# A change to a kernel

A Trainium2 kernel in raw Bass. Each change is traced through the code before it is run; then its result is given, and at the end why.

## The inputs

The reference program's inputs, by name, type and shape:

~~~text
L0_attn_hidden: float32 [4, 512, 256]
L0_attn_time_decay: float32 [256]
L0_attn_time_first: float32 [256]
L0_attn_time_mix_key: float32 [1, 1, 256]
L0_attn_time_mix_value: float32 [1, 1, 256]
L0_attn_time_mix_receptance: float32 [1, 1, 256]
L0_attn_Wk: float32 [256, 256]
L0_attn_Wv: float32 [256, 256]
L0_attn_Wr: float32 [256, 256]
L0_attn_Wo: float32 [256, 256]
L0_ffn_w_router: float32 [16, 256]
L0_ffn_w_gate: float32 [16, 256, 256]
L0_ffn_w_up: float32 [16, 256, 256]
L0_ffn_w_down: float32 [16, 256, 256]
~~~

## The kernel

This version passes the check below. Parts that the changes do not touch are left out, as marked.

~~~python
import concourse.bass as bass
from concourse import mybir
from contextlib import ExitStack
BATCH, SEQ, D = 4, 512, 256
E, TOPK = 16, 4
P = 128
C = D // P
TOK = BATCH * SEQ
T = TOK // P
TB = SEQ // P
ROWS = TOK * TOPK
OUTER = 4
# ... lines 13 to 15 left out
NP = NEED + 2 * BLOCKS
NT = 2 * NP
# ... lines 18 to 21 left out
def rwkv_times_moe(nc, x_in, vec_in, wkT_in, wvT_in, wrT_in, woT_in, wrouT_in, wg_in, wu_in, wd_in, out):
    f32, i32 = mybir.dt.float32, mybir.dt.int32
    f16 = mybir.dt.float16
    ALU = mybir.AluOpType
    ACT = mybir.ActivationFunctionType
    X = mybir.AxisListType.X
# ... lines 28 to 35 left out
    with ctx:
        def sb(name, shape, dt=f32):
            return ctx.enter_context(nc.sbuf_tensor(name, shape, dt))
        def sem(name):
            return ctx.enter_context(nc.semaphore(name))
        wbig = sb("wbig", [P, 3 * C * E * D])
        wgu = wbig[:, 0:2 * C * E * D].rearrange("p (e c n) -> p e c n", c=C, e=E)
        wdn = wbig[:, 2 * C * E * D:].rearrange("p (c e n) -> p c e n", c=C, e=E)
        kT = sb("kT", [P, C, TOK])
        vT = sb("vT", [P, C, TOK])
        rT = sb("rT", [P, C, TOK])
        woT = sb("woT", [P, C, D])
        ident = sb("ident", [P, P])
        vec = sb("vec", [P, 5 * C])
        decay = sb("decay", [P, C])
        tok_idx = sb("tok_idx", [P, NT + 2], i32)
        dst_idx = sb("dst_idx", [P, NT], i32)
        tile_expert = sb("tile_expert", [1, NT], i32)
        used = sb("used", [1, 4], i32)
        slot_done = sb("slot_done", [1, 2 * (TOPK - 1)], i32)
# ... lines 56 to 77 stand in the diff
        hT = carve(2 * 2 * D).rearrange("p (b j c t) -> p b j c t", b=2, j=2, c=C)
        ysb = carve(2 * 2 * D).rearrange("p (b j n) -> p b j n", b=2, j=2)
        mrun = carve(SEQ + 1)
# ... lines 81 to 83 left out
        ta = carve(SEQ)
        tb = carve(SEQ)
        xg_late = carve(2 * 2 * D).rearrange("p (b j n) -> p b j n", b=2, j=2)
# ... lines 87 to 100 stand in the diff
                return v
            names = "abc"[:len(shape)]
            return v.rearrange(f"p ({' '.join(names)}) -> p {' '.join(names)}", **dict(zip(names, shape)))
        stats = scratch(T, 6)
        mv = scratch(T, 2)
        veps, rstd, nbias = (scratch(T) for _ in range(3))
# ... lines 107 to 142 stand in the diff
        xre = [kT[:, n % C, (n // C) * SEQ:(n // C + 1) * SEQ].rearrange("p (t n) -> p t n", n=D) for n in range(T // 2)]
        ps = ctx.enter_context(nc.psum_tensor("ps", [P, 8, 512], f32))
        B_XT, B_G, B_HT, B_Y, B_R = 0, 1, 5, 6, 7
        XN_BANK = [(B_XT, B_Y), (B_HT, B_G + 3)]
# ... lines 147 to 173 stand in the diff
        ended_ready, ended_psum, experts_ready = sem("ended_ready"), sem("ended_psum"), sem("experts_ready")
        index_ready, dst_ready = sem("index_ready"), sem("dst_ready")
        pool_turn = sem("pool_turn")
        gi_ready, si_ready, ei_ready = sem("gi_ready"), sem("si_ready"), sem("ei_ready")
        xg_in = [sem(f"xg_in{i}") for i in range(XG)]
        y_out = [sem(f"y_out{i}") for i in range(2)]
        xt_psum, xt_ready = sem("xt_psum"), sem("xt_ready")
        gu_psum, sg_ready, h_ready = sem("gu_psum"), sem("sg_ready"), sem("h_ready")
        ht_psum, ht_ready = sem("ht_psum"), sem("ht_ready")
        y_psum, y_ready = sem("y_psum"), sem("y_ready")
        args_ready, exps_ready = sem("args_ready"), sem("exps_ready")
        wkv_ready = sem("wkv_ready")
        dve_step, pool_step = sem("dve_step"), sem("pool_step")
        y_in = [sem(f"y_in{i}") for i in range(TOPK - 1)]
        y_last_in = [sem(f"y_last_in{i}") for i in range(T // 2)]
        xre_in = sem("xre_in")
        acc_ready, silu_ready, s_psum, ffn_times_s, res_ready = (
            sem("acc_ready"), sem("silu_ready"), sem("s_psum"), sem("ffn_times_s"), sem("res_ready"))
        out_stored = sem("out_stored")
        def wait(eng, s, value):
            if not isinstance(value, int) or value > 0:
                eng.wait_ge(s, value)
# ... lines 196 to 205 left out
        def _(sp):
            for b in range(BATCH):
                sp.dma_start(x_sb[:, b * TB:(b + 1) * TB, :], x_v[:, b]).then_inc(x_in_s[b], 16)
            sp.dma_start(woT[:, :, :], woT_in.rearrange("(c p) n -> p c n", p=P)).then_inc(wo_in, 16)
            for b in range(BATCH):
                sp.wait_ge(xn_ready[b], 1)
                sp.dma_start(xn_v[:, b], x_sb[:, b * TB:(b + 1) * TB, :]).then_inc(xn_stored, 16)
            for half, src in ((0, wg_in), (1, wu_in)):
                for c in range(C):
# ... lines 215 to 229 stand in the diff
                    sp.dma_start(xre[n], out_order(x_in)[:, 2 * n:2 * n + 2, :]).then_inc(xre_in, 16)
            for b in range(BATCH - 1):
# ... lines 232 to 236 left out
            for s in range(TOPK - 1):
                if s == TOPK - 2:
                    reload(BATCH - 1)
                for par in range(2):
                    sp.wait_ge(y_out[par], counts[2 * s + par])
                sp.dma_start(y4[:, :, s, :], y_v[:, :, s, :]).then_inc(y_in[s], 16)
            sp.wait_ge(y_psum, pairs)
            for i in range(2):
                sp.wait_ge(y_out[i], scattered)
            for n in range(T // 2):
                sp.dma_start(y4[:, 2 * n:2 * n + 2, TOPK - 1, :], y_v[:, 2 * n:2 * n + 2, TOPK - 1, :]).then_inc(y_last_in[n], 16)
            for n in range(T // 2):
                sp.wait_ge(res_ready, n + 1)
                sp.dma_start(out_v[:, 2 * n:2 * n + 2, :], acc[:, 2 * n:2 * n + 2, :]).then_inc(out_stored, 16)
            sp.wait_ge(out_stored, 16 * (T // 2))
        @block.gpsimd
        def _(pool):
            done = [0]
            def link(ins):
                done[0] += 1
                ins.then_inc(pool_step, 1)
                pool.wait_ge(pool_step, done[0])
            link(pool.memset(ident[:, :], 0.0))
            pool.affine_select(out=ident[:, :], in_=ident[:, :], compare_op=ALU.not_equal, fill=1.0,
                               base=0, pattern=[[-1, P]], channel_multiplier=1).then_inc(consts, 1)
            pool.memset(mhalf, -0.5).then_inc(consts, 1)
            link(pool.memset(keep, 1.0))
# ... lines 264 to 273 stand in the diff
                          allow_small_or_imprecise_dtypes=True).then_inc(consts, 1)
            pool.wait_ge(consts, N_CONSTS)
            for b in range(BATCH):
                t = slice(b * TB, (b + 1) * TB)
# ... lines 278 to 321 stand in the diff
                    pool.sem_inc(pool_turn, 1)
            def gather_indices(o, half):
                for b in range(XG):
                    if half == 1:
                        wait_alone(xg_in[b], 32 * (2 * o))
                    else:
# ... lines 328 to 334 stand in the diff
                        wait_alone(y_out[par], 16 * (PAIRS * o) if half == 1 else 16 * (PAIRS * o - PAIRS // 2))
                pool.tensor_copy(s_idx[:, PAIRS * half:PAIRS * (half + 1)],
                                 dst_idx[:, bass.ds(2 * PAIRS * o + PAIRS * half, PAIRS)]).then_inc(si_ready, 1)
                wait_alone(si_ready, 2 * o + half + 1)
            def gather(i, par, idx, n):
                wait_alone(xt_psum, i - XG + 1)
                for j in range(2):
                    pool.indirect_dma_start(out=xg[par][:, j, :], out_offset=None, in_=xn_rows,
                                            in_offset=bass.IndirectOffsetOnAxis(ap=idx[:, n + j:n + j + 1], axis=0)
                                            ).then_inc(xg_in[par], 16)
# ... lines 345 to 351 left out
            def step(o):
                for u in range(PAIRS):
                    i = o * PAIRS + u
                    if u == 2:
                        gather_indices(o, 1)
                    if u == 6:
# ... lines 358 to 364 stand in the diff
                        scatter_indices(o, 0)
                    if u == 7:
                        scatter_indices(o, 1)
                    if u >= LAG:
# ... lines 369 to 375 stand in the diff
            gather(NEED, NEED % XG, tok_idx, 2 * NEED)
            scatter(NEED - LAG, 0, dst_idx, 2 * (NEED - LAG))
# ... lines 378 to 382 left out
            pool.tensor_copy(e_idx[:, :], dst_idx[:, bass.ds(2 * last, 2 * (LAG - 1))]).then_inc(ei_ready, 1)
# ... lines 384 to 388 left out
            for n in BACK:
                tt = slice(2 * n, 2 * n + 2)
                pool.wait_ge(scaled_ready, n - BACK[0] + 1)
                add(n, y4[:, tt, 0, :], y4[:, tt, 1, :], half_ready)
            for n in BACK:
                tt = slice(2 * n, 2 * n + 2)
# ... lines 395 to 402 left out
        def _(act):
            for dst, src in ((vec[:, :], vec_in), (wrou[:, :, :], wrouT_in.rearrange("(c p) n -> p c n", p=P))):
                act.dma_start(dst, src).then_inc(route_in, 16)
            for w, src in enumerate((wkT_in, wvT_in, wrT_in)):
                act.dma_start(wT[w], src.rearrange("(c p) n -> p c n", p=P)).then_inc(proj_in, 16)
# ... lines 408 to 437 stand in the diff
                        n = (b * 3 + w) * C + c
                        act.wait_ge(proj_psum, n + 1)
                        dst = (kT, vT, rT)[w][:, c, b * SEQ:(b + 1) * SEQ]
                        src = ps[:, B_G + n % 4, :]
                        if w == 2 and n < 3 * C:
                            act.wait_ge(xn_stored, 16 * BATCH)
                        if w == 2:
# ... lines 445 to 452 stand in the diff
                nc.scalar.copy(xTg[:, par].rearrange("p j c t -> p (j c t)"), ps[:, B_XT, :]).then_inc(xt_ready, 1)
            def silu(i, par):
                act.wait_ge(gu_psum, i + 1)
                wait(act, h_ready, i - 1)
                nc.scalar.activation(sg[:, par], ps[:, B_G + 2 * par:B_G + 2 * par + 2, 0:D], ACT.Silu).then_inc(sg_ready, 1)
            def evac_y(i, par, before):
                act.wait_ge(y_psum, i + 1)
                wait(act, y_out[par], 16 * before)
                nc.scalar.copy(ysb[:, par].rearrange("p j n -> p (j n)"), ps[:, B_Y, :]).then_inc(y_ready, 1)
# ... lines 462 to 493 left out
            for n in range(T // 2):
                act.wait_ge(acc_ready, n + 1)
                tt = slice(2 * n, 2 * n + 2)
                nc.scalar.activation(acc[:, tt, :], acc[:, tt, :], ACT.Silu).then_inc(silu_ready, 1)
        @block.tensor
        def _(pe):
            def product(dst, lhsT, rhs):
                for c in range(C):
# ... lines 502 to 552 stand in the diff
            placed = [0]
            def place_rows(tiles):
                for t in range(placed[0], placed[0] + tiles):
                    pe.wait_ge(ohA_ready, t + 1)
                    pe.wait_ge(ohB_ready, t + 1)
                    for s in range(TOPK):
                        ins = nc.tensor.matmul(table[1 - s // 2], ohB[:, t % RING, s], ohA[:, t % RING, s],
# ... lines 560 to 570 stand in the diff
                wait(pe, xt_ready, i)
                for j in range(2):
# ... lines 573 to 579 left out
            def transpose_h(i, par):
                pe.wait_ge(h_ready, i + 1)
                wait(pe, ht_ready, i)
# ... lines 583 to 596 left out
            def pair(i, u, first=None):
# ... lines 598 to 602 left out
                wait(pe, h_ready, i - 1)
# ... lines 604 to 606 left out
                else:
                    before = experts_of(i - 1)
                    transpose_h(i - 1, 1 - par)
                gate_up(par, 1, now[1]).then_inc(gu_psum, 1)
                if not first:
                    down(i - 1, 1 - par, before)
            def step(o):
# ... lines 614 to 620 stand in the diff
            transpose_x(0, 0)
            pe.wait_ge(wgu_in, 16 * 4)
            pe.wait_ge(proj_out, BATCH * 3 * C)
# ... lines 624 to 633 left out
            pe.wait_ge(wkv_ready, C * BATCH)
# ... lines 635 to 647 left out
        def _(dve):
            V = nc.vector
            base, done = [0], [0]
            def link(ins):
                done[0] += 1
                ins.then_inc(dve_step, 1)
                dve.wait_ge(dve_step, base[0] + done[0])
# ... lines 655 to 660 stand in the diff
                    for t in range(b * TB, (b + 1) * TB):
                        ins = V.bn_stats(stats[:, t, :], x_sb[:, t, :])
# ... lines 663 to 666 left out
                if 0 < b <= 2:
# ... lines 668 to 670 left out
                    V.scalar_tensor_tensor(out=nbias[:, t], in0=mv[:, t, 0], scalar=-1.0, in1=rstd[:, t],
                                           op0=ALU.mult, op1=ALU.mult).then_inc(nbias_ready, 1)
            for b in (2, 3):
                dve.wait_ge(var_ready, b + 1)
                dve.wait_ge(rstd_ready, b + 1)
# ... lines 676 to 739 stand in the diff
                link(V.reciprocal(rinv, rsum))
                V.tensor_tensor(eq4, by_slot(slot), srow.unsqueeze(1).unsqueeze(3).to_broadcast([P, T, TOPK, E]), ALU.is_equal)
# ... lines 742 to 747 left out
                link(V.tensor_tensor(late4, eq4, by_slot(coef), ALU.mult))
                V.tensor_reduce(coef4[:, :, :], late4, X, ALU.add).then_inc(weights_ready, 1)
# ... lines 750 to 758 stand in the diff
                V.tensor_scalar(used[:, 1:2], used[:, 2:3], 1 - LAG, None, ALU.add)
                V.tensor_scalar(used[:, 3:4], used[:, 2:3], 4, None, ALU.logical_shift_left).then_inc(slots_known, 1)
# ... lines 761 to 763 left out
                    V.tensor_scalar(slot_done.rearrange("p (s a) -> p a s", a=2)[:, par, :], endp[:, par, :], 5, None,
                                    ALU.logical_shift_left).then_inc(slots_known, 1)
# ... lines 766 to 784 stand in the diff
                    ins = V.tensor_scalar(ohB[:, t % RING, s], iota16, prow[:, t, s:s + 1], val[:, 1 - s % 2, t:t + 1],
                                          ALU.is_equal, ALU.mult)
                ins.then_inc(ohA_ready, 1)
            dve.wait_ge(oh_used, T)
            V.memset(tok_idx[:, NT:], 0)
# ... lines 790 to 807 stand in the diff
                V.tensor_copy(hT[:, par].rearrange("p j c t -> p (j c t)"), ps[:, B_HT, :]).then_inc(ht_ready, 1)
            def hidden(i, par):
                dve.wait_ge(sg_ready, i + 1)
                wait(dve, ht_psum, i - 1)
                V.tensor_tensor(hid[:, par], sg[:, par], ps[:, B_G + 2 * par:B_G + 2 * par + 2, D:2 * D], ALU.mult).then_inc(h_ready, 1)
# ... lines 813 to 896 left out
            def gated(n):
                tt = slice(2 * n, 2 * n + 2)
# ... lines 899 to 931 left out
~~~

## The check

Each version is built for the chip and then run in the instruction-level simulator with its race detector on. The run must end, and the outputs must be finite and agree with the reference within bounds. A version can fail by a data race, a semaphore race, a deadlock, NaN or inf, wrong values, a read of memory that it has not written, or a refusal by the build. The simulator fills memory that was never written with NaN and refuses most reads of bytes that still belong to an earlier tile. The race detector takes semaphore waits and drains, with what follows from them, as order. Queue order serves between TensorE's matmuls and transposes, except in the row-tile case below; on another engine it does not order a compute instruction's write after an earlier compute instruction's read, whatever the distance. It also counts as data races, when nothing orders them, two engines on one PSUM bank and 32-partition quadrant, reads included; two matmuls from different row tiles of one tiling mode into one bank and quadrant; and two Pool instructions in which different Q7 cores both read or both write the same 16 partitions, the cores being counted from each operand's start partition. A wait on an engine's compute instruction covers its earlier compute instructions. Most reads of SBUF or PSUM bytes last written under another tensor's name are refused, padding included.

## Change 1, to the kernel above

~~~diff
--- before.py
+++ after.py
@@ -56,22 +56,21 @@
         coef4 = sb("coef4", [P, T, TOPK])
         XG = 4
         LAG = 6
-        xg_own = sb("xg", [P, 2, 2, D])
         g_idx = sb("g_idx", [P, 2 * PAIRS], i32)
         s_idx = sb("s_idx", [P, 2 * PAIRS], i32)
         e_idx = sb("e_idx", [P, 2 * (LAG - 1)], i32)
         XNT = C * BATCH * (SEQ + 1)
         MIXN = C * SEQ
-        arena = sb("arena", [P, XNT + 5 * MIXN + 3 * C * D])
+        arena = sb("arena", [P, XNT + 6 * MIXN + 3 * C * D])
         at = [0]
         def carve(n):
             at[0] += n
             return arena[:, at[0] - n:at[0]]
         xnT = carve(XNT).rearrange("p (c b s) -> p c b s", c=C, b=BATCH)
-        diff = [carve(MIXN).rearrange("p (c s) -> p c s", c=C) for _ in range(2)]
-        mix = [carve(MIXN).rearrange("p (c s) -> p c s", c=C) for _ in range(3)]
+        mix = [[carve(MIXN).rearrange("p (c s) -> p c s", c=C) for _ in range(3)] for _ in range(2)]
         wT = [carve(C * D).rearrange("p (c n) -> p c n", c=C) for _ in range(3)]
         at[0] = 0
+        xg_own = carve(2 * 2 * D).rearrange("p (b j n) -> p b j n", b=2, j=2)
         xTg = carve(2 * 2 * D).rearrange("p (b j c t) -> p b j c t", b=2, j=2, c=C)
         sg = carve(2 * 2 * D).rearrange("p (b j n) -> p b j n", b=2, j=2)
         hid = carve(2 * 2 * D).rearrange("p (b j n) -> p b j n", b=2, j=2)
@@ -87,14 +86,15 @@
         xg = [xg_own[:, 0], xg_own[:, 1], xg_late[:, 0], xg_late[:, 1]]
         wrou = sb("wrou", [P, C, E])
         x_sb = rT[:, :, :].rearrange("p c (t n) -> p (c t) n", n=D)
-        EARLY, LATE = 16, 7
-        wdn_flat = wbig[:, 2 * C * E * D:]
-        scr_at, scr_end = [C * E * D - (EARLY + LATE) * D], [C * E * D - LATE * D]
+        SCR = 16
+        late = sb("late", [P, 7 * D])
+        lgT = vT[0:E, 1, :].rearrange("e (b s) -> e b s", b=BATCH)
+        scr_of, scr_at, scr_end = [wbig[:, 2 * C * E * D:]], [C * E * D - SCR * D], [C * E * D]
         def scratch(*shape):
             n = 1
             for s in shape:
                 n *= s
-            v = wdn_flat[:, scr_at[0]:scr_at[0] + n]
+            v = scr_of[0][:, scr_at[0]:scr_at[0] + n]
             scr_at[0] += n
             assert scr_at[0] <= scr_end[0]
             if len(shape) == 1:
@@ -107,36 +107,37 @@
         mhalf = scratch(TB)
         cgt = scratch(T)
         gt, eq, pre, pos = (scratch(T, E) for _ in range(4))
-        incl, sel_by_e = (scratch(E, T) for _ in range(2))
         ntile, base_row, ones16 = (scratch(E) for _ in range(3))
         ntilei = scratch(E).bitcast(i32)
         m8, k8 = (scratch(T, 8) for _ in range(2))
-        posi, ptilei, prowi = (scratch(T, TOPK).bitcast(i32) for _ in range(3))
-        before, ones = scratch(P), scratch(P)
-        tdiag, tcol, ended = scratch(E)[0:E], scratch(1)[0:E], scratch(NT)[0:E]
-        scr_at[0], scr_end[0] = C * E * D - LATE * D, C * E * D
-        prob, sel, slot, keep, z = (scratch(T, E) for _ in range(5))
+        ntr = scratch(E).bitcast(i32)
+        posi, prowi = (scratch(T, TOPK).bitcast(i32) for _ in range(2))
+        before, ones = (scratch(P // 2).bitcast(f16) for _ in range(2))
+        tdiag, tcol, ended = scratch(E)[0:E], scratch(1)[0:E], scratch(NT // 2).bitcast(f16)[0:E]
+        scr_of[0], scr_at[0], scr_end[0] = late, 0, 7 * D
+        prob, slot, keep, z = (scratch(T, E) for _ in range(4))
+        sel_flat = scratch(T * E // 2).bitcast(f16)
+        sel = sel_flat.rearrange("p (t e) -> p t e", t=T)
         rsum, rinv, wsum, winv = (scratch(T) for _ in range(4))
         ptile, prow = scratch(T * TOPK // 2).bitcast(f16), scratch(T, TOPK)
         val = scratch(2, T)
         iota_row = scratch(P)
         iota16 = scratch(P // 2).bitcast(f16)
+        iota_rows16 = scratch(NT // 2).bitcast(f16)
+        unmix = scratch(3 * C)
         srow = scratch(TOPK)
         padv = scratch(1)
         padt = scratch(NT)
         endi, endp = scratch(TOPK)[0:1].bitcast(i32), scratch(2, TOPK - 1)[0:1].bitcast(i32)
         tend = scratch(E)
         dve_slots = lambda t: 2 + t % 2
-        RING = 8
+        RING = 4
         ohA = sb("ohA", [P, RING, TOPK, NT], f16)
         ohB = sb("ohB", [P, RING, TOPK, P], f16)
-        assert RING * TOPK * P == 2 * 2 * T * TOPK * E
-        late_prod = ohB[:, :, :, :].rearrange("p r s n -> p (r s n)").bitcast(f32)[:, 0:T * TOPK * E].rearrange("p (t n) -> p t n", t=T)
-        eqs = ohB[:, :, :, :].rearrange("p r s n -> p (r s n)").bitcast(f32)[:, T * TOPK * E:].rearrange("p (t n) -> p t n", t=T)
-        wsel = ohA[:, :, :, :].rearrange("p r s n -> p (r s n)").bitcast(f32)[:, 0:T * E].rearrange("p (t n) -> p t n", t=T)
-        coef = ohA[:, :, :, :].rearrange("p r s n -> p (r s n)").bitcast(f32)[:, T * E:2 * T * E].rearrange("p (t n) -> p t n", t=T)
-        after_ohA = ohA[:, :, :, :].rearrange("p r s n -> p (r s n)").bitcast(f32)[:, 2 * T * E:]
-        signed, token, odd, high = (after_ohA[:, n * NT:(n + 1) * NT] for n in range(4))
+        late_prod, eqs = (mix[0][w].rearrange("p c (u n) -> p (c u) n", n=TOPK * E) for w in range(2))
+        wsel, coef = (mix[0][2][:, 0, n * T * E:(n + 1) * T * E].rearrange("p (t n) -> p t n", t=T) for n in range(2))
+        flat_ohA = ohA[:, :, :, :].rearrange("p r s n -> p (r s n)").bitcast(f32)
+        signed, token, odd, high = (flat_ohA[:, n * NT:(n + 1) * NT] for n in range(4))
         y4 = wbig[:, 0:T * TOPK * D].rearrange("p (s t n) -> p t s n", t=T, s=TOPK)
         acc = wbig[:, T * TOPK * D:T * (TOPK + 1) * D].rearrange("p (t n) -> p t n", t=T)
         assert (TOPK - 1) * T * D <= (E - TOPK + 1) * 2 * C * D and T * TOPK * D <= 2 * C * E * D
@@ -147,27 +148,28 @@
         S_BANK = [B_G, B_G + 1, B_G + 2, B_G + 3, B_R, B_XT, B_HT, B_Y]
         FRONT, BACK = range(5), range(5, T // 2)
         logits = ps[:, B_R, 0:T * E].rearrange("p (t e) -> p t e", t=T)
-        prefix = ps[:, B_Y, 0:T * E].rearrange("p (t e) -> p t e", t=T)
-        totals = ps[:, B_Y, T * E:(T + 1) * E]
+        LG_BANK = [B_G, B_G + 1, B_G, B_G + 2]
+        prefix = ps[:, B_Y, 0:(T + 1) * E].rearrange("p (t e) -> p t e", t=T + 1)
+        totals = prefix[:, T, :]
         table = [ps[:, B_HT, 0:NT], ps[:, B_XT, 0:NT]]
         x_in_s = [sem(f"x_in{b}") for b in range(BATCH)]
         route_in, proj_in, wo_in = sem("route_in"), sem("proj_in"), sem("wo_in")
         wgu_in, wdn_in = sem("wgu_in"), sem("wdn_in")
         xn_stored = sem("xn_stored")
         consts = sem("consts")
-        N_CONSTS = 12
+        N_CONSTS = 13
         var_ready, rstd_ready, nbias_ready = sem("var_ready"), sem("rstd_ready"), sem("nbias_ready")
-        rmul_ready, rmix_ready = sem("rmul_ready"), sem("rmix_ready")
-        vmul_ready, vmix_ready = sem("vmul_ready"), sem("vmix_ready")
+        lg_psum, lg_ready = sem("lg_psum"), sem("lg_ready")
+        unmix_ready, shift_ready = sem("unmix_ready"), sem("shift_ready")
         scaled_ready, half_ready, back_ready = sem("scaled_ready"), sem("half_ready"), sem("back_ready")
         xn_ready = [sem(f"xn_ready{b}") for b in range(BATCH)]
         xnt_psum, xnt_ready = sem("xnt_psum"), sem("xnt_ready")
         zcol = sem("zcol")
-        diff_ready, mix_ready = sem("diff_ready"), sem("mix_ready")
+        mix_ready = sem("mix_ready")
         decay_ready = sem("decay_ready")
         proj_psum, proj_out = sem("proj_psum"), sem("proj_out")
         logits_ready, z_ready, ez_ready = sem("logits_ready"), sem("z_ready"), sem("ez_ready")
-        sel_ready, incl_ready, count_ready = sem("sel_ready"), sem("incl_ready"), sem("count_ready")
+        sel_ready, count_ready = sem("sel_ready"), sem("count_ready")
         digits_ready = sem("digits_ready")
         ohA_ready, ohB_ready, oh_used = sem("ohA_ready"), sem("ohB_ready"), sem("oh_used")
         slots_known, weights_ready = sem("slots_known"), sem("weights_ready")
@@ -215,15 +217,11 @@
                     sp.dma_start(wgu[:, :, c, half * D:(half + 1) * D],
                                  src.rearrange("e (c p) n -> c p e n", p=P)[c]).then_inc(wgu_in, 16)
             wd_v = wd_in.rearrange("e (c p) n -> c p e n", p=P)
-            early_e = C * E - EARLY - LATE
-            sp.dma_start(wdn[:, 0, 0:early_e], wd_v[0][:, 0:early_e]).then_inc(wdn_in, 16)
+            assert SCR == E
+            sp.dma_start(wdn[:, 0], wd_v[0]).then_inc(wdn_in, 16)
             sp.wait_ge(experts_ready, 1)
-            sp.dma_start(wdn[:, 0, early_e:], wd_v[0][:, early_e:]).then_inc(wdn_in, 16)
-            sp.dma_start(wdn[:, 1, 0:E - LATE], wd_v[1][:, 0:E - LATE]).then_inc(wdn_in, 16)
-            sp.wait_ge(index_ready, 1)
+            sp.dma_start(wdn[:, 1], wd_v[1]).then_inc(wdn_in, 16)
             sp.wait_ge(slots_known, 3)
-            sp.wait_ge(weights_ready, 1)
-            sp.dma_start(wdn[:, 1, E - LATE:], wd_v[1][:, E - LATE:]).then_inc(wdn_in, 16)
             def reload(b):
                 sp.wait_ge(wkv_ready, C * (b + 1))
                 for n in range(C * b, C * (b + 1)):
@@ -264,10 +262,11 @@
             pool.memset(keep[:, :, 0:1], 0.0).then_inc(consts, 1)
             pool.memset(ones, 1.0).then_inc(consts, 1)
             pool.memset(ones16, 1.0).then_inc(consts, 1)
-            link(pool.memset(before, -1.0))
-            pool.affine_select(out=before, in_=before, compare_op=ALU.is_ge, fill=0.0,
-                               base=0, pattern=[[-1, P]], channel_multiplier=1).then_inc(consts, 1)
+            link(pool.memset(before, 1.0))
+            pool.affine_select(out=before, in_=before, compare_op=ALU.is_gt, fill=0.0,
+                               base=0, pattern=[[1, P]], channel_multiplier=-1).then_inc(consts, 1)
             for dst, pattern, base, chan in ((iota_row, [[1, P]], 0, 0), (iota16, [[1, P]], 0, 0),
+                                             (iota_rows16, [[P, NT]], 0, 0),
                                              (srow, [[1, TOPK]], 1, 0), (padv, [[1, 1]], ROWS + 1, 1),
                                              (val[:, 0, :], [[P, T]], 1, 1), (val[:, 1, :], [[-P, T]], -1, -1)):
                 pool.iota(dst, pattern, base=base, channel_multiplier=chan,
@@ -278,44 +277,17 @@
                 pool.wait_ge(var_ready, b + 1)
                 link(pool.tensor_scalar(veps[:, t], mv[:, t, 1], LN_EPS, None, ALU.add))
                 pool.tensor_tensor(rstd[:, t], veps[:, t], mhalf, ALU.pow).then_inc(rstd_ready, 1)
-            def token_diff(b):
-                pool.wait_ge(xnt_ready, C * (b + 1))
-                if b == 1:
-                    pool.wait_ge(zcol, 1)
-                    pool.wait_ge(diff_ready, 1)
-                if b >= 2:
-                    pool.wait_ge(mix_ready, b)
-                    pool.wait_ge(rmul_ready, b - 1)
-                pool.tensor_tensor(diff[b % 2], xnT[:, :, b, 1:SEQ + 1], xnT[:, :, b, 0:SEQ], ALU.subtract).then_inc(diff_ready, 1)
-            def add_before(b, w):
-                if w == 2:
-                    pool.wait_ge(rmul_ready, b + 1)
-                    pool.tensor_tensor(mix[2], mix[2], xnT[:, :, b, 0:SEQ], ALU.add).then_inc(rmix_ready, 1)
-                else:
-                    pool.wait_ge(vmul_ready, b)
-                    pool.tensor_tensor(mix[1], mix[1], xnT[:, :, b, 0:SEQ], ALU.add).then_inc(vmix_ready, 1)
-            token_diff(1)
-            add_before(0, 2)
-            token_diff(2)
-            add_before(1, 1)
-            add_before(1, 2)
-            token_diff(3)
-            add_before(2, 1)
             pool.wait_ge(digits_ready, 1)
             for t in range(T):
-                if t == 7:
-                    add_before(2, 2)
-                if t == 14:
-                    add_before(3, 1)
                 if t >= RING:
                     pool.wait_ge(oh_used, t - RING + 1)
                 for s in range(dve_slots(t), TOPK):
                     ins = pool.tensor_scalar(ohB[:, t % RING, s], iota_row, prow[:, t, s:s + 1], val[:, 1 - s % 2, t:t + 1],
                                              ALU.is_equal, ALU.mult)
                 ins.then_inc(ohB_ready, 1)
-            add_before(3, 2)
             pool.wait_ge(index_ready, 1)
             pool.wait_ge(xn_stored, 16 * BATCH)
+            pool.wait_ge(mix_ready, 2 * 3)
             def wait_alone(s, value):
                 wait(pool, s, value)
                 if not isinstance(value, int):
@@ -328,7 +300,7 @@
                         wait_alone(xg_in[b], 32 * (2 * o - 1))
                 pool.tensor_copy(g_idx[:, PAIRS * half:PAIRS * (half + 1)],
                                  tok_idx[:, bass.ds(2 * PAIRS * o + PAIRS * half, PAIRS)]).then_inc(gi_ready, 1)
-                wait_alone(gi_ready, 2 * o + half + 1)
+                wait_alone(gi_ready, 2 * o + half)
             def scatter_indices(o, half):
                 if not isinstance(o, int) or o > 0:
                     for par in range(2):
@@ -358,7 +330,7 @@
                         gather_indices(o + 1, 0)
                     if u == 2 and isinstance(o, int) and o == 0:
                         pool.wait_ge(proj_psum, BATCH * 3 * C)
-                    gather(i, u % XG, g_idx, 2 * u)
+                    gather(i, u % XG, tok_idx if isinstance(o, int) and o == 0 and u < XG else g_idx, 2 * u)
                     if u == 4:
                         if isinstance(o, int) and o == 0:
                             pool.wait_ge(dst_ready, 1)
@@ -369,7 +341,6 @@
                         scatter(i - LAG, u % 2, s_idx, 2 * (u - LAG))
                     elif not isinstance(o, int) or o > 0:
                         scatter(i - LAG, u % 2, s_idx, 2 * (u - LAG + PAIRS))
-            gather_indices(0, 0)
             outer_steps(pool, step)
             pool.wait_ge(slots_known, 3)
             blocks, last = pairs_used(pool)
@@ -408,30 +379,37 @@
             def normalise(b):
                 act.wait_ge(nbias_ready, b + 1)
                 for t in range(b * TB, (b + 1) * TB):
-                    ins = nc.scalar.activation(x_sb[:, t, :], x_sb[:, t, :], ACT.Identity,
-                                               bias=nbias[:, t:t + 1], scale=rstd[:, t:t + 1])
-                ins.then_inc(xn_ready[b], 1)
+                    nc.scalar.activation(x_sb[:, t, :], x_sb[:, t, :], ACT.Identity,
+                                         bias=nbias[:, t:t + 1], scale=rstd[:, t:t + 1]).then_inc(xn_ready[b], 1)
             def evac_xnt(b):
                 for c in range(C):
                     act.wait_ge(xnt_psum, C * b + c + 1)
                     nc.scalar.copy(xnT[:, c, b, 1:SEQ + 1], ps[:, XN_BANK[b % 2][c], :]).then_inc(xnt_ready, 1)
-            def scale_diff(b, w):
-                act.wait_ge(diff_ready, b + 1)
+            def shifted(b, w):
+                act.wait_ge(xnt_ready, C * (b + 1))
                 if b == 0:
-                    act.wait_ge(route_in, 16 * 2)
-                wait(act, proj_psum, ((b - 1) * 3 + w + 1) * C)
+                    act.wait_ge(zcol, 1)
+                    act.wait_ge(unmix_ready, 1)
+                if b >= 2:
+                    act.wait_ge(proj_psum, ((b - 2) * 3 + w + 1) * C)
                 for c in range(C):
-                    ins = nc.scalar.activation(mix[w][:, c, :], diff[b % 2][:, c, :], ACT.Copy,
-                                               scale=vec[:, (2 + w) * C + c:(2 + w) * C + c + 1])
-                ins.then_inc(rmul_ready if w == 2 else vmul_ready, 1)
+                    ins = nc.scalar.activation(mix[b % 2][w][:, c, :], xnT[:, c, b, 0:SEQ], ACT.Copy,
+                                               scale=unmix[:, w * C + c:w * C + c + 1])
+                ins.then_inc(shift_ready, 1)
+            act.wait_ge(route_in, 16 * 2)
+            nc.scalar.activation(decay[:, :], vec[:, 0:C], ACT.Exp).then_inc(decay_ready, 1)
             normalise(0)
             normalise(1)
-            for b in range(BATCH):
-                evac_xnt(b)
-            scale_diff(0, 2)
-            nc.scalar.activation(decay[:, :], vec[:, 0:C], ACT.Exp).then_inc(decay_ready, 1)
-            act.wait_ge(z_ready, 1)
-            nc.scalar.activation(prob, z, ACT.Exp).then_inc(ez_ready, 1)
+            evac_xnt(0)
+            evac_xnt(1)
+            shifted(0, 0)
+            shifted(0, 1)
+            evac_xnt(2)
+            shifted(0, 2)
+            shifted(1, 0)
+            evac_xnt(3)
+            shifted(1, 1)
+            shifted(1, 2)
             for b in range(BATCH):
                 for w in range(3):
                     for c in range(C):
@@ -445,8 +423,11 @@
                             nc.scalar.activation(dst, src, ACT.Sigmoid).then_inc(proj_out, 1)
                         else:
                             nc.scalar.copy(dst, src).then_inc(proj_out, 1)
-                    if b + 1 < BATCH and w > 0:
-                        scale_diff(b + 1, w)
+                    if b == 0 and w == 0:
+                        act.wait_ge(z_ready, 1)
+                        nc.scalar.activation(prob, z, ACT.Exp).then_inc(ez_ready, 1)
+                    if b + 2 < BATCH:
+                        shifted(b + 2, w)
             def evac_x(i, par):
                 act.wait_ge(xt_psum, i + 1)
                 wait(act, gu_psum, i - 1)
@@ -502,51 +483,65 @@
                     ins = nc.tensor.matmul(dst, lhsT(c), rhs(c), start=(c == 0), stop=(c == C - 1))
                 return ins
             def transpose_xn(b):
-                pe.wait_ge(xn_ready[b], 1)
                 for c in range(C):
                     wait(pe, xnt_ready, C * (b - 2) + c + 1)
                     for t in range(TB):
+                        if c == 0:
+                            pe.wait_ge(xn_ready[b], t + 1)
                         ins = nc.tensor.transpose(ps[:, XN_BANK[b % 2][c], t * P:(t + 1) * P],
                                                   x_sb[:, b * TB + t, c * P:(c + 1) * P], ident[:, :])
                     ins.then_inc(xnt_psum, 1)
             def route(b):
                 pe.wait_ge(xnt_ready, C * (b + 1))
-                for t in range(b * TB, (b + 1) * TB):
-                    at_t = 1 + (t - b * TB) * P
-                    ins = product(logits[:, t, :], lambda c: xnT[:, c, b, at_t:at_t + P], lambda c: wrou[:, c, :])
+                if b == 2:
+                    pe.wait_ge(lg_ready, 1)
+                product(ps[0:E, LG_BANK[b], :], lambda c: wrou[:, c, :], lambda c: xnT[:, c, b, 1:SEQ + 1]).then_inc(lg_psum, 1)
+            def logits_back(b):
+                pe.wait_ge(lg_ready, b + 1)
+                for t in range(TB):
+                    ins = nc.tensor.transpose(logits[:, b * TB + t, :], lgT[:, b, t * P:(t + 1) * P], ident[0:E, 0:E])
                 ins.then_inc(logits_ready, 1)
             pe.wait_ge(consts, N_CONSTS)
             transpose_xn(0)
             transpose_xn(1)
             pe.wait_ge(route_in, 16 * 2)
-            for b in range(2, BATCH):
-                route(b - 2)
-                transpose_xn(b)
-            route(BATCH - 2)
-            route(BATCH - 1)
+            route(0)
+            transpose_xn(2)
+            route(1)
+            logits_back(0)
+            transpose_xn(3)
+            route(2)
+            logits_back(1)
+            route(3)
+            logits_back(2)
             pe.wait_ge(proj_in, 16 * 3)
             def project(b, between=lambda n: None):
                 for w in range(3):
-                    if w == 0 or b == 0 and w == 1:
-                        pe.wait_ge(mix_ready, b + 1 + (w if b == 0 else 1))
-                    elif w == 1:
-                        pe.wait_ge(vmix_ready, b)
-                    else:
-                        pe.wait_ge(rmix_ready, b + 1)
+                    pe.wait_ge(mix_ready, b * 3 + w + 1)
                     for c in range(C):
                         n = (b * 3 + w) * C + c
                         wait(pe, proj_out, n - 3)
                         product(ps[:, B_G + n % 4, :], lambda h: wT[w][:, h, c * P:(c + 1) * P],
-                                lambda h: mix[w][:, h, :]).then_inc(proj_psum, 1)
+                                lambda h: mix[b % 2][w][:, h, :]).then_inc(proj_psum, 1)
                         between(w * C + c)
-            def count_rows(n):
+            def count_rows(b):
+                pe.wait_ge(sel_ready, b + 1)
+                for t in range(b * TB, (b + 1) * TB):
+                    later = T - t
+                    nc.tensor.matmul(prefix[:, t + 1:, :], ones, sel[:, t, :].unsqueeze(1).to_broadcast([P, later, E]),
+                                     start=(t == 0), stop=False)
+                    ins = nc.tensor.matmul(prefix[:, t, :], before, sel[:, t, :], start=(t == 0), stop=(t == T - 1))
+                if b == BATCH - 1:
+                    ins.then_inc(count_ready, 1)
+            def between0(n):
+                if n == 0:
+                    logits_back(BATCH - 1)
+                    count_rows(0)
+                    count_rows(1)
+                if n == 1:
+                    count_rows(2)
                 if n == 2:
-                    flat_sel = sel.rearrange("p t e -> p (t e)")
-                    pe.wait_ge(sel_ready, 1)
-                    nc.tensor.matmul(ps[:, B_Y, 0:T * E], before, flat_sel, start=True, stop=False)
-                    pe.wait_ge(incl_ready, 1)
-                    nc.tensor.matmul(ps[:, B_Y, 0:T * E], ones, incl.rearrange("p e t -> p t e"), start=False, stop=True)
-                    nc.tensor.matmul(totals, ones, incl[:, :, T - 1], start=True, stop=True).then_inc(count_ready, 1)
+                    count_rows(3)
             def count_ended():
                 pe.wait_ge(ended_ready, 1)
                 nc.tensor.matmul(ps[0:1, B_R, 0:NT], ones[0:E, 0:1], ended, start=True, stop=True).then_inc(ended_psum, 1)
@@ -560,11 +555,11 @@
                                                start=(t == 0 and s % 2 == 0), stop=(t == T - 1 and s % 2 == 1))
                     ins.then_inc(oh_used, 1)
                 placed[0] += tiles
-            project(0, count_rows)
-            project(1, lambda n: place_rows((0, 0, 0, 1, 2, 2)[n]))
+            project(0, between0)
+            project(1, lambda n: place_rows((0, 1, 1, 1, 1, 2)[n]))
             count_ended()
-            project(2, lambda n: place_rows((2, 2, 2, 2, 3, 0)[n]))
-            project(3)
+            project(2, lambda n: place_rows((1, 1, 1, 2, 1, 1)[n]))
+            project(3, lambda n: place_rows((2, 1, 0, 0, 0, 0)[n]))
             assert placed[0] == T
             def transpose_x(i, b):
                 pe.wait_ge(xg_in[b], 8 * (i - b + XG))
@@ -614,7 +609,7 @@
                 first = isinstance(o, int) and o == 0
                 for u in range(PAIRS):
                     if first and u == 1:
-                        pe.wait_ge(wdn_in, 16 * 4)
+                        pe.wait_ge(wdn_in, 16 * 2)
                     pair(o * PAIRS + u, u, first_experts if first and u == 0 else None)
             pe.wait_ge(experts_ready, 1)
             first_experts = experts_of(0)
@@ -655,6 +650,8 @@
             def inner(a, n=E):
                 return a.unsqueeze(2).to_broadcast([a.shape[0], a.shape[1], n])
             V.memset(xnT[:, :, :, 0:1], 0.0).then_inc(zcol, 1)
+            dve.wait_ge(route_in, 16 * 2)
+            V.tensor_scalar(unmix, vec[:, 2 * C:5 * C], -1.0, 1.0, ALU.mult, ALU.add).then_inc(unmix_ready, 1)
             for b in range(BATCH + 1):
                 if b < BATCH:
                     dve.wait_ge(x_in_s[b], 16)
@@ -676,64 +673,67 @@
                 for t in range(b * TB, (b + 1) * TB):
                     ins = V.tensor_scalar(x_sb[:, t, :], x_sb[:, t, :], mv[:, t, 0:1], rstd[:, t:t + 1],
                                           ALU.subtract, ALU.mult)
-                ins.then_inc(xn_ready[b], 1)
-            dve.wait_ge(xnt_ready, C)
-            dve.wait_ge(zcol, 1)
-            V.tensor_tensor(diff[0], xnT[:, :, 0, 1:SEQ + 1], xnT[:, :, 0, 0:SEQ], ALU.subtract).then_inc(diff_ready, 1)
-            def mixes(b):
-                dve.wait_ge(diff_ready, b + 1)
-                if b == 0:
-                    dve.wait_ge(route_in, 16 * 2)
-                for w in range(2 if b == 0 else 1):
-                    wait(dve, proj_psum, ((b - 1) * 3 + w + 1) * C)
-                    for c in range(C):
-                        m = vec[:, (2 + w) * C + c:(2 + w) * C + c + 1]
-                        ins = V.scalar_tensor_tensor(out=mix[w][:, c, :], in0=diff[b % 2][:, c, :], scalar=m,
-                                                     in1=xnT[:, c, b, 0:SEQ], op0=ALU.mult, op1=ALU.add)
-                    ins.then_inc(mix_ready, 1)
-            mixes(0)
+                ins.then_inc(xn_ready[b], TB)
+            def mixed(b, w):
+                dve.wait_ge(shift_ready, b * 3 + w + 1)
+                for c in range(C):
+                    ins = V.scalar_tensor_tensor(out=mix[b % 2][w][:, c, :], in0=xnT[:, c, b, 1:SEQ + 1],
+                                                 scalar=vec[:, (2 + w) * C + c:(2 + w) * C + c + 1],
+                                                 in1=mix[b % 2][w][:, c, :], op0=ALU.mult, op1=ALU.add)
+                ins.then_inc(mix_ready, 1)
             flat = lambda a: a.rearrange("p a b -> p (a b)")
-            dve.wait_ge(logits_ready, BATCH)
-            for t in range(T):
-                ins = V.max(m8[:, t, :], logits[:, t, :])
-            link(ins)
-            kth = m8[:, :, TOPK - 1]
+            def evac_logits(b):
+                dve.wait_ge(lg_psum, b + 1)
+                V.tensor_copy(lgT[:, b, :], ps[0:E, LG_BANK[b], :]).then_inc(lg_ready, 1)
+            def choose(b):
+                tt = slice(b * TB, (b + 1) * TB)
+                dve.wait_ge(logits_ready, b + 1)
+                for t in range(b * TB, (b + 1) * TB):
+                    ins = V.max(m8[:, t, :], logits[:, t, :])
+                link(ins)
+                kth = m8[:, tt, TOPK - 1]
+                V.tensor_tensor(gt[:, tt], logits[:, tt], inner(kth), ALU.is_gt)
+                link(V.tensor_tensor(eq[:, tt], logits[:, tt], inner(kth), ALU.is_equal))
+                V.tensor_reduce(cgt[:, tt], gt[:, tt], X, ALU.add)
+                link(V.tensor_tensor_scan(flat(pre[:, tt]), flat(keep[:, tt]), flat(eq[:, tt]), 0.0, ALU.mult, ALU.add))
+                link(V.tensor_tensor(pre[:, tt], pre[:, tt], inner(cgt[:, tt]), ALU.add))
+                link(V.scalar_tensor_tensor(out=eq[:, tt], in0=pre[:, tt], scalar=float(TOPK), in1=eq[:, tt],
+                                            op0=ALU.is_le, op1=ALU.mult))
+                V.tensor_tensor(sel[:, tt], gt[:, tt], eq[:, tt], ALU.add).then_inc(sel_ready, 1)
             dve.wait_ge(consts, N_CONSTS)
-            V.tensor_tensor(gt, logits, inner(kth), ALU.is_gt)
-            link(V.tensor_tensor(eq, logits, inner(kth), ALU.is_equal))
-            V.tensor_reduce(cgt, gt, X, ALU.add)
-            link(V.tensor_tensor_scan(flat(pre), flat(keep), flat(eq), 0.0, ALU.mult, ALU.add))
-            link(V.tensor_tensor(pre, pre, inner(cgt), ALU.add))
-            link(V.scalar_tensor_tensor(out=eq, in0=pre, scalar=float(TOPK), in1=eq, op0=ALU.is_le, op1=ALU.mult))
-            link(V.tensor_tensor(sel_by_e.rearrange("p e t -> p t e"), gt, eq, ALU.add))
-            V.tensor_tensor(sel, gt, eq, ALU.add).then_inc(sel_ready, 1)
-            V.tensor_tensor_scan(flat(incl), flat(keep), flat(sel_by_e), 0.0, ALU.mult, ALU.add).then_inc(incl_ready, 1)
-            dve.wait_ge(sel_ready, 1)
+            evac_logits(0)
+            mixed(0, 0)
+            evac_logits(1)
+            choose(0)
+            mixed(0, 1)
+            evac_logits(2)
+            choose(1)
+            mixed(0, 2)
+            evac_logits(3)
+            choose(2)
+            choose(3)
+            dve.wait_ge(sel_ready, BATCH)
             V.tensor_tensor(z, logits, inner(m8[:, :, 0]), ALU.subtract).then_inc(z_ready, 1)
             dve.wait_ge(count_ready, 1)
             link(V.tensor_scalar(ntilei, totals, float(P - 1), None, ALU.add))
-            link(V.tensor_scalar(ntilei, ntilei, 7, None, ALU.logical_shift_right))
-            link(V.tensor_copy(ntile, ntilei))
+            link(V.tensor_scalar(ntr, ntilei, P - 1, None, ALU.bitwise_and))
+            link(V.tensor_tensor(ntile, ntilei, ntr, ALU.subtract))
             link(V.tensor_tensor_scan(tend, ones16, ntile, 0.0, ALU.mult, ALU.add))
-            link(V.tensor_tensor(base_row, tend, ntile, ALU.subtract))
-            link(V.tensor_scalar(base_row, base_row, float(P), 1.0, ALU.mult, ALU.add))
-            link(V.tensor_tensor(pos, prefix, base_row.unsqueeze(1).to_broadcast([P, T, E]), ALU.add))
+            link(V.scalar_tensor_tensor(out=base_row, in0=tend, scalar=1.0, in1=ntile, op0=ALU.add, op1=ALU.subtract))
+            link(V.tensor_tensor(pos, prefix[:, 0:T, :], base_row.unsqueeze(1).to_broadcast([P, T, E]), ALU.add))
             link(V.tensor_tensor(pos, pos, sel, ALU.mult))
             for t in range(T):
                 ins = V.max(k8[:, t, :], pos[:, t, :])
             link(ins)
             link(V.tensor_scalar(posi, k8[:, :, 0:TOPK], -1.0, None, ALU.add))
-            V.tensor_scalar(ptilei, posi, 7, None, ALU.logical_shift_right)
             link(V.tensor_scalar(prowi, posi, P - 1, None, ALU.bitwise_and))
             V.tensor_copy(prow, prowi)
-            V.tensor_copy(ptile, flat(ptilei)).then_inc(digits_ready, 1)
-            dve.wait_ge(decay_ready, 1)
-            V.tensor_scalar(decay[:, :], decay[:, :], -1.0, None, ALU.mult)
-            mixes(1)
+            V.tensor_tensor(ptile.rearrange("p (t s) -> p t s", t=T), posi, prowi, ALU.subtract).then_inc(digits_ready, 1)
             eq4 = eqs.rearrange("p t (s e) -> p t s e", s=TOPK)
             by_slot = lambda a: a.unsqueeze(2).to_broadcast([P, T, TOPK, E])
             def row_weights():
                 dve.wait_ge(ez_ready, 1)
+                dve.wait_ge(proj_psum, (BATCH - 1) * 3 * C)
                 V.tensor_reduce(rsum, prob, X, ALU.add)
                 link(V.tensor_tensor_scan(flat(slot), flat(keep), flat(sel), 0.0, ALU.mult, ALU.add))
                 V.tensor_tensor(slot, slot, sel, ALU.mult)
@@ -750,9 +750,9 @@
             def ended_before():
                 link(V.tensor_tensor(tdiag, tend[0:E, :], ident[0:E, 0:E], ALU.mult))
                 link(V.tensor_reduce(tcol, tdiag, X, ALU.add))
-                V.tensor_scalar(ended, iota_row[0:E, 0:NT], tcol, None, ALU.is_ge).then_inc(ended_ready, 1)
+                V.tensor_scalar(ended, iota_row[0:E, 0:NT], float(P), tcol, ALU.mult, ALU.is_ge).then_inc(ended_ready, 1)
             def slots_done():
-                link(V.tensor_copy(endi, tend[0:1, E - TOPK:E]))
+                link(V.tensor_scalar(endi, tend[0:1, E - TOPK:E], 1.0 / P, None, ALU.mult))
                 link(V.tensor_scalar(used[:, 0:1], endi[:, TOPK - 1:TOPK], 3, None, ALU.add))
                 link(V.tensor_scalar(used[:, 0:1], used[:, 0:1], 2, None, ALU.logical_shift_right))
                 link(V.tensor_scalar(used[:, 2:3], used[:, 0:1], 1, None, ALU.logical_shift_left))
@@ -766,19 +766,21 @@
             def expert_of_tiles():
                 dve.wait_ge(ended_psum, 1)
                 V.tensor_scalar(tile_expert[:, :], ps[0:1, B_R, 0:NT], float(E - 1), None, ALU.min).then_inc(experts_ready, 1)
-            ended_before()
             dve.wait_ge(digits_ready, 1)
+            MIX_AT = {0: (1, 0), 2: (1, 1), 4: (1, 2), 6: (2, 0), 8: (2, 1), 9: (2, 2), 11: (3, 0), 13: (3, 1)}
             for t in range(T):
-                if t == T // 2 + 1:
+                if t in MIX_AT:
+                    mixed(*MIX_AT[t])
+                if t == 6:
+                    ended_before()
+                if t == 10:
                     expert_of_tiles()
-                if t == T // 2:
-                    mixes(2)
                 if t % 2 == 0:
                     r = t % RING
                     if t >= RING:
                         dve.wait_ge(oh_used, t + 2 - RING)
                     V.tensor_tensor(ohA[:, r:r + 2].rearrange("p r s n -> p (r s) n"),
-                                    iota16[:, 0:NT].unsqueeze(1).to_broadcast([P, 2 * TOPK, NT]),
+                                    iota_rows16.unsqueeze(1).to_broadcast([P, 2 * TOPK, NT]),
                                     ptile[:, t * TOPK:(t + 2) * TOPK].unsqueeze(2).to_broadcast([P, 2 * TOPK, NT]),
                                     ALU.is_equal)
                 for s in range(dve_slots(t)):
@@ -790,18 +792,17 @@
             V.tensor_scalar(high[:, :], table[1], 0.0, float(2 * TOK), ALU.not_equal, ALU.mult)
             link(V.tensor_copy(signed[:, :], table[0]))
             link(V.tensor_tensor(signed[:, :], signed[:, :], table[1], ALU.add))
+            link(V.scalar_tensor_tensor(out=token[:, :], in0=signed[:, :], scalar=-1.0, in1=signed[:, :], op0=ALU.mult, op1=ALU.max))
+            link(V.tensor_scalar(dst_idx[:, :], token[:, :], -1.0, None, ALU.add))
+            V.tensor_scalar(tok_idx[:, 0:NT], dst_idx[:, :], TOK - 1, None, ALU.bitwise_and).then_inc(index_ready, 1)
+            mixed(3, 2)
             V.tensor_scalar(padt, signed[:, :], 0.0, padv, ALU.is_equal, ALU.mult)
-            link(V.scalar_tensor_tensor(out=token[:, :], in0=signed[:, :], scalar=-1.0, in1=signed[:, :], op0=ALU.mult, op1=ALU.max))
-            link(V.scalar_tensor_tensor(out=dst_idx[:, :], in0=token[:, :], scalar=-1.0, in1=padt, op0=ALU.add, op1=ALU.add))
-            V.tensor_scalar(tok_idx[:, 0:NT], dst_idx[:, :], TOK - 1, None, ALU.bitwise_and).then_inc(index_ready, 1)
-            mixes(3)
-            V.tensor_copy(token[:, :], dst_idx[:, :])
             link(V.tensor_scalar(odd[:, :], signed[:, :], 0.0, float(TOK), ALU.is_lt, ALU.mult))
-            link(V.tensor_tensor(token[:, :], token[:, :], odd[:, :], ALU.add))
-            V.tensor_tensor(dst_idx[:, :], token[:, :], high[:, :], ALU.add).then_inc(dst_ready, 1)
+            V.scalar_tensor_tensor(out=token[:, :], in0=token[:, :], scalar=-1.0, in1=padt, op0=ALU.add, op1=ALU.add)
+            link(V.tensor_tensor(odd[:, :], odd[:, :], high[:, :], ALU.add))
+            V.tensor_tensor(dst_idx[:, :], token[:, :], odd[:, :], ALU.add).then_inc(dst_ready, 1)
             slots_done()
             row_weights()
-            dve.wait_ge(rmix_ready, BATCH)
             def evac_h(i, par):
                 dve.wait_ge(ht_psum, i + 1)
                 wait(dve, y_psum, i - 1)
~~~

### Trace

1. The diff, hunk by hunk:
- Layout: `xg_own` moves into `arena`, which grows by one MIXN. `diff` goes and `mix` becomes 2x3.
- Scratch: one block of `wdn[:,1]` plus a new `late` tensor. `lgT` lies on `vT[0:E,1,:]`. `before`, `ones`, `ended` and `sel` become f16. `RING` goes from 8 to 4.
- PSUM: `LG_BANK` uses banks 1,2,1,3 and `prefix` widens to T+1 rows. Semaphores `lg_psum`, `lg_ready`, `unmix_ready` and `shift_ready` are new; `N_CONSTS` becomes 13.
- SP: `wdn` comes in two DMAs.
- Pool: f16 `before`, a new `iota_rows16`, the mixing work removed, and the first gathers read `tok_idx`.
- ACT: `normalise` increments `xn_ready[b]` per tile; `shifted` replaces `scale_diff`.
- PE: per-tile waits in `transpose_xn`; new `route`, `logits_back`, `count_rows`.
- DVE: `xn_ready[b]` by TB; new `mixed`, `evac_logits`, `choose`; digits kept as multiples of 128; `dst_idx` recomputed.

2. Late scratch. With T=16 and E=16: four of 256 make 1024, `sel` 128, four of 16 make 64, `ptile` 32, `prow` 64, `val` 32, `iota_row` 128, `iota16` 64. The sum is 1536 of 1792 words. The rest depends on NT, which rests on NEED and BLOCKS, whose defining lines are left out; at about 80 it ends near 1693. The builder's own assert guards it.

3. `wdn[:,1]` is filled after `experts_ready`. Does anything still read the scratch there? `experts_ready` comes from DVE at t=10, after `ended_before` at t=6 and after the count steps. PE's reads of `before` and `ones` precede `count_ready` and `ended_psum`, both waited by DVE. The values used later (`prow`, `val`, `ptile`, `slot`, `keep`, `tend`) are in `late`. Closed. PE's wait of 16*2 on `wdn_in` matches the two DMAs.

4. Gather indices. `gather_indices(0,0)` is gone. At o=0, pairs u=0..3 read `tok_idx`. At u=2, half 1 is copied and `gi_ready` is 1; the wait is 2*0+1=1. At u=6, o+1=1 and half 0: the count is 2 and the wait 2*1+0=2. The numbers agree.

5. `iota_rows16` holds multiples of 128 in f16. A value 79*128 has a 7-bit significand, so it is exact; `ptile` is posi minus its low seven bits, also such a multiple. The comparison is exact.

6. Semaphore `xn_ready[b]`. The old ACT code put one increment on the last of four activations: `ins.then_inc(xn_ready[b], 1)`. The new code increments on each: `nc.scalar.activation(x_sb[:, t, :], ...).then_inc(xn_ready[b], 1)`. The consumers are PE, which now waits t+1, and SP. The SP lines are printed and in no hunk: `sp.wait_ge(xn_ready[b], 1)` then `sp.dma_start(xn_v[:, b], x_sb[:, b * TB:(b + 1) * TB, :])`.

7. Values by hand for b=0, TB=4. ACT finishes tile 0 and the semaphore becomes 1. SP's wait of 1 passes. The DMA reads x_sb tiles 0,1,2,3. ACT still has to write tiles 1, 2 and 3 in place, raising the semaphore to 2, 3 and 4. Could another SP wait order it? Before this wait SP only issues the x loads and the `woT` load, and the printed lines between `dma_start(woT...)` and the store are complete. Nothing covers tiles 1 to 3. The same holds for b=1. For b=2 and 3, DVE increments by TB after its last tile, so a wait of 1 there covers all four. The store of b=0 therefore reads SBUF bytes that ACT writes with no order between them.

8. Logits in bank 7. `logits_back(b)` on PE writes bank B_R=7 over all 128 partitions after `pe.wait_ge(lg_ready, b + 1)`. DVE runs evac_logits(0), mixed(0,0), evac_logits(1), choose(0). `lg_ready` reaches 2 at evac_logits(1), before choose(0). PE then reaches logits_back(1) through transpose_xn(3) and route(2), whose waits are `xn_ready[3]`, `xnt_ready` and `lg_ready` 1. None depends on choose(0). choose(0) waits only for `logits_ready` 1 and then reads bank 7 with `V.max(m8[:, t, :], logits[:, t, :])`. So a DVE read and a PE write share bank 7 and all quadrants unordered. The Trainium skill's PSUM page says such a pairing is a collision even at disjoint columns. choose(1) against logits_back(2), which waits `lg_ready` 3 from evac_logits(2) before choose(1), is the same.

9. `LG_BANK` reuse. route(2) on bank 1 waits `lg_ready` 1. Project n=0 on bank 1 follows logits_back(2), which waited 3. Route(3) uses bank 3; its evacuation is waited by logits_back(3) in between0(0), before n=2. Closed.

10. `lgT` under `vT`. ACT's first write of vT[:,1,0:512] is n=3, after `proj_psum` 4. PE's logits_back(3) was issued after n=0, and a wait on an engine's compute instruction covers its earlier compute instructions. Closed.

11. `mix` reuse. shifted(2,w) writes mix[0][w] after `proj_psum` (w+1)*2, so the b=0 products have read it. `late_prod` and `eqs` on mix[0] wait for `proj_psum` 3*3*2=18, which covers all of project(2). Closed.

12. Deadlock ahead of these faults? SP's store needs only ACT's first tile of batch 0; ACT's `nbias_ready` comes from DVE, fed by Pool's `rstd_ready`. `unmix` waits only for `route_in`. The chain advances, so the store is reached. The f16 operands of `count_rows` are both f16, and `ended` pairs with f16 `ones`, so no refusal is evident.

13. Weighing: step 7 is met earliest, has no ordering edge on any schedule, and concerns printed, unchanged lines. Step 8 is a second unordered pair, on a PSUM bank. Wrong values in `xn` could follow from step 7, but the race detector should report the unordered access first. The forecast is a data race.

Verdict before the run: it fails with a data race (chance of passing: 3 in 100).

### Result

The version failed with a data race.

~~~text
RaceCondition: Single-core race (core 0)
READ(rT) without proper synchronization with prior op WRITE(rT) which is Activation instruction #8, but this READ is only synchronized with Activation instructions through #7. The current op is SDMA packets on HWDGE queue of SP (qSPDynamicHW) engines 0,1,2,3,4,5,6,7,8,9,10,11,12,13,14,15 (#5 on engine 0).
Prior Instruction I-853 : ACT Activation out=[dt.float32@rT_set+256:[[4096, 128], [1, 256]]] in=[dt.float32@rT_set+256:[[4096, 128], [1, 256]], dt.float32@wbig_set+20641:[[24576, 128], [1, 1]], dt.float32@wbig_set+20625:[[24576, 128], [1, 1]], 0] func=ActivationFunctionType.Identity  update:S[xn_ready0]++1
Current Instruction I-58 :  SP DMACopy wait:S[xn_ready0]>=1 out=[dt.float32@xn_rows_set:[[256, 128], [32768, 4], [1, 256]]] in=[dt.float32@rT_set:[[4096, 128], [256, 4], [1, 256]]] queue=qSPDynamicHW mode=Copy oob_is_err=True cce_op=AluOpType.bypass single_packet=False ant_dge_precooked=True  update:S[xn_stored]+=16
~~~

## Trying a fix

Step 7 found it: SP's `xn_ready0` wait of 1 covers Activation #7, while #8 writes x_sb tile 1 (`rT_set+256`). SP must wait TB. Three hidden faults are mended too: step 8's bank 7 pairs, a second `start` in `count_rows`, and the dropped negation of `decay`.

~~~diff
--- before.py
+++ after.py
@@ -211,5 +211,5 @@
             sp.dma_start(woT[:, :, :], woT_in.rearrange("(c p) n -> p c n", p=P)).then_inc(wo_in, 16)
             for b in range(BATCH):
-                sp.wait_ge(xn_ready[b], 1)
+                sp.wait_ge(xn_ready[b], TB)
                 sp.dma_start(xn_v[:, b], x_sb[:, b * TB:(b + 1) * TB, :]).then_inc(xn_stored, 16)
             for half, src in ((0, wg_in), (1, wu_in)):
@@ -499,4 +499,5 @@
             def logits_back(b):
                 pe.wait_ge(lg_ready, b + 1)
+                wait(pe, sel_ready, b)
                 for t in range(TB):
                     ins = nc.tensor.transpose(logits[:, b * TB + t, :], lgT[:, b, t * P:(t + 1) * P], ident[0:E, 0:E])
@@ -529,7 +530,7 @@
                 for t in range(b * TB, (b + 1) * TB):
                     later = T - t
-                    nc.tensor.matmul(prefix[:, t + 1:, :], ones, sel[:, t, :].unsqueeze(1).to_broadcast([P, later, E]),
-                                     start=(t == 0), stop=False)
-                    ins = nc.tensor.matmul(prefix[:, t, :], before, sel[:, t, :], start=(t == 0), stop=(t == T - 1))
+                    nc.tensor.matmul(prefix[:, t, :], before, sel[:, t, :], start=(t == 0), stop=(t == 0))
+                    ins = nc.tensor.matmul(prefix[:, t + 1:, :], ones, sel[:, t, :].unsqueeze(1).to_broadcast([P, later, E]),
+                                           start=(t == 0), stop=(t == T - 1))
                 if b == BATCH - 1:
                     ins.then_inc(count_ready, 1)
@@ -730,4 +731,6 @@
             V.tensor_copy(prow, prowi)
             V.tensor_tensor(ptile.rearrange("p (t s) -> p t s", t=T), posi, prowi, ALU.subtract).then_inc(digits_ready, 1)
+            dve.wait_ge(decay_ready, 1)
+            V.tensor_scalar(decay[:, :], decay[:, :], -1.0, None, ALU.mult)
             eq4 = eqs.rearrange("p t (s e) -> p t s e", s=TOPK)
             by_slot = lambda a: a.unsqueeze(2).to_broadcast([P, T, TOPK, E])
~~~

Every batch raises `xn_ready[b]` to TB, so the store follows all four tiles. `logits_back(b)` now follows `choose(b-1)`, which needs only `route(b)` and `logits_back(b-1)`, both issued earlier: no cycle. In `count_rows` row 0 is complete before the bank's last `start`, so no later sum loses its bits. Negating `decay` restores what the unchanged readers likely expect. The left-out users of `arena` and `decay` remain the main risk. Chance of passing: 76 in 100.

The patched version passed the check.

The run confirms that SP's TB wait cures the reported race; the patched version was not run on a chip. None of the four hunks was tested alone. That the dropped negation of `decay` was a fault is inferred, since the readers of `decay` are left out. `wait(pe, sel_ready, b)` orders more than needed: `choose` last reads `logits` in the `eq` comparison. The forecast's "needs only" is false: `mixed(0, b-1)` comes first and waits for `shift_ready`, still without a cycle.

## Why change 1 failed

The rule comes from the message and the check's text: a semaphore wait on an engine's compute instructions orders a read only after those whose increments it counts, the engine's earlier compute instructions and what those in turn follow. In the kernel before the change the same SP line was safe, because the single increment sat on the last activation. Batches 2 and 3 stay safe: DVE adds TB after its last tile.

The fault could show on a chip. The Trainium skill calls the engines unsynchronised and says DMA engines do not wait on semaphores themselves, the issuing sequencer does. So `xn_rows` may receive unnormalised rows, and the gathers read them; not run.

The trace in hindsight. The forecast of a data race was right. Step 7 decided it, after step 6 found the changed increments. Step 8's fault was never reported by a run; the patched version removes it with a wait on `sel_ready`. The trace missed two changes: the removed negation of `decay`, and `start=(t == 0)` on the `before` matmul after the `ones` matmul. By the Trainium skill that second start clears the bits of the whole bank, so tile 0's counts are overwritten at t=1. The patched version restores the negation and issues `before` first.

To carry over. When a change moves a semaphore increment from the last instruction of a loop to every one, recount each waiter of that semaphore on every queue, including waits that no hunk touches.
